# A change to a kernel

A Trainium2 kernel in raw Bass. Each change is traced through the code before it is run; then its result is given, and at the end why.

## The inputs

The reference program's inputs, by name, type and shape:

~~~text
x: float32 [8, 256, 512]
ctx_2048: float32 [8, 256, 512]
L0_xattn_ssm_kernel: float32 [32, 512]
L0_xattn_D: float32 [32]
L0_ffn_gate_w: float32 [16, 512]
L0_ffn_w_gate: float32 [16, 512, 352]
L0_ffn_w_up: float32 [16, 512, 352]
L0_ffn_w_down: float32 [16, 352, 512]
L0_ffn_sw_gate: float32 [512, 704]
L0_ffn_sw_up: float32 [512, 704]
L0_ffn_sw_down: float32 [704, 512]
~~~

## The kernel

This version passes the check below. Parts that the changes do not touch are left out, as marked.

~~~python
import concourse.bass as bass
from concourse import mybir
from contextlib import ExitStack
fp32 = mybir.dt.float32
fp32r = mybir.dt.float32r
bf16 = mybir.dt.bfloat16
int32 = mybir.dt.int32
ALU = mybir.AluOpType
ACT = mybir.ActivationFunctionType
AX = mybir.AxisListType
P = 128
PASSES = ((0, 0), (0, 1), (1, 0))
# ... lines 13 to 15 left out
def xattn_moe_kernel(nc, x, ctx, taps, skip, gate_w, w_gate, w_up, w_down, sw_gate, sw_up, sw_down, out):
    B, ROWS, L = x.shape
    H = taps.shape[0]
    HD = ROWS // H
    E, _, I = w_gate.shape
    IS = sw_gate.shape[1]
    CAP, TOPK, EPS = 256, 4, 1e-5
    T = B * ROWS
    LB = L // P
    GH = 4
    GR = GH * HD
    NG = H // GH
    TR = P // B
    TT = GR // TR
    GT = TT * P
    PAIRS = HD * (HD + 1) // 2
    PW = PAIRS * B
    POFF = [B * sum(HD - d for d in range(s)) for s in range(HD + 1)]
    TW = P + L
    SJ = -(-IS // P)
# ... lines 36 to 42 stand in the diff
    NT = NG * TT
    TE = NT * E
    FAR = float(1 << 20)
# ... lines 46 to 56 left out
    with es:
        def sem(name):
            return es.enter_context(nc.semaphore(name))
# ... lines 60 to 62 left out
        cursor = [arena_base]
        def place(name, shape, dt):
            size = 1
            for n in shape[1:]:
                size *= n
            size = -(-size * (2 if dt == bf16 else 4) // 32) * 32
            t = nc.alloc_sbuf_tensor_at(name, shape, dt, offset=cursor[0])
            cursor[0] += size
            assert cursor[0] <= arena_base + arena_bytes, (name, cursor[0])
            return t
        ident = place("ident", [P, P], fp32)
        same_b = place("same_b", [P, P], bf16)
        before_in_b = place("before_in_b", [P, P], bf16)
# ... lines 76 to 83 stand in the diff
        tok_i = place("tok_i", [P, TE], int32)
        carrier = place("carrier", [P, 3], fp32)
# ... lines 86 to 93 stand in the diff
        xrs = place("xrs", [P, TT], fp32)
        xnm = place("xnm", [P, TT], fp32)
        xnb = place("xnb", [P, TT], fp32)
        tstat = place("tstat", [P, TT, 6], fp32)
        tmv = place("tmv", [P, TT, 2], fp32)
        tve = place("tve", [P, TT], fp32)
        trs = place("trs", [P, TT], fp32)
# ... lines 101 to 107 stand in the diff
        sil = place("sil", [P, 2, CAP], fp32)
        mid = place("mid", [P, 2, CAP], fp32)
        stage_at = cursor[0]
        midh = place("midh", [P, SJ, CAP], fp32r)
        midl = place("midl", [P, SJ, CAP], fp32r)
        ffn_end = cursor[0]
        cursor[0] = stage_at
        sw_raw = place("sw_raw", [P, 2, 2 * IS], fp32)
        cursor[0] = ffn_end
# ... lines 117 to 119 left out
        zone = cursor[0]
        x_t = place("x_t", [P, 3, TT, L], fp32)
        spare_at = cursor[0] - TT * L * 4
# ... lines 123 to 125 left out
        spare_end = cursor[0] - LB * GR * B * 4
# ... lines 127 to 129 left out
        kvh_at = cursor[0]
        kvh = place("kvh", [P, 2, LB, PW], fp32r)
        kvl = place("kvl", [P, 2, LB, PW], fp32r)
        kvl_end = cursor[0]
        for n in range(2):
            cursor[0] = kvh_at + (2 * n + 1) * LB * PW * 4
            kv_more.append(place(f"kv_more{n}", [P, LB, PW], fp32))
        assert cursor[0] == kvl_end
        toep = [place(f"toep{n}", [P, 2, L], fp32r) for n in range(2)]
        oT = place("oT", [P, LB, GR * B], fp32)
        prod_at = cursor[0]
        prod = place("prod", [P, 2, LB, HD * B // 2, HD, 2], fp32)
        cursor[0] = prod_at
        tap_rows = place("tap_rows", [H, L], fp32)
        pad = place("pad", [H, TW], fp32)
        padhl = place("padhl", [H, 2, TW], fp32r)
# ... lines 146 to 151 stand in the diff
        rep = place("rep", [P, NT, PADW], fp32)
        top8 = place("top8", [P, NT, 8], fp32)
        r_max = place("r_max", [P, NT], fp32)
# ... lines 155 to 162 left out
        V = place("V", [P, TE, 6], bf16)
        run_b = place("run_b", [P, TE], bf16)
        tot_b = place("tot_b", [P, TE], bf16)
        assert cursor[0] <= spare_end
        cursor[0] = zone
        VH = place("VH", [P, TE, HALVES, 6], bf16)
        in_half = place("in_half", [P, HALVES, TE], bf16)
        assert cursor[0] <= spare_at
        cursor[0] = spare_end
# ... lines 172 to 183 left out
        slot_rows = place("slot_rows", [P, E, HALVES], int32)
        slot_wts = place("slot_wts", [P, E, HALVES], fp32)
        cursor[0] = shared_at
# ... lines 187 to 193 stand in the diff
            return x1[:, 1, :, :] if piece == LB + 1 else yo[:]
        yb = es.enter_context(nc.psum_tensor("yb", [P, LB, 512], fp32))
        gu = es.enter_context(nc.psum_tensor("gu", [P, 2, 512], fp32))
        mb = es.enter_context(nc.psum_tensor("mb", [P, 2, 512], fp32))
        weighed = [yo, xn]
        egu = [gu[:, 0, :], gu[:, 1, :], yb[:, 3, :]]
# ... lines 200 to 203 left out
        swraw_in = [sem(f"swraw_in{piece}") for piece in range(LB)]
# ... lines 205 to 210 left out
        rows_in = [sem("rows_in0"), sem("rows_in1")]
        added = sem("added")
        consts = sem("consts")
        pad_ok, taps_hl = sem("pad_ok"), sem("taps_hl")
        gate_t, gate_h, gate_l = sem("gate_t"), sem("gate_h"), sem("gate_l")
        sw_h, sw_l = sem("sw_h"), sem("sw_l")
        sw_lp = sem("sw_lp")
        x_pow, t_pow = sem("x_pow"), sem("t_pow")
        x_stat, x_rs, x_nrm = sem("x_stat"), sem("x_rs"), sem("x_nrm")
        c_tr, q_tr = sem("c_tr"), sem("q_tr")
# ... lines 221 to 230 left out
        lgT_ok, lg_tr, lg_ok = sem("lgT_ok"), sem("lg_tr"), sem("lg_ok")
        gu_mm, sil_ok, mid_ok, mid_h, mid_l = sem("gu_mm"), sem("sil_ok"), sem("mid_ok"), sem("mid_h"), sem("mid_l")
# ... lines 233 to 258 left out
        def raw_shared(piece):
            if piece == 2:
                return x1[:].rearrange("p a t l -> p (a t l)")[:, 0:2 * IS]
            return sw_raw[:, piece % 2 if piece < 2 else 0, :]
# ... lines 263 to 269 left out
        def gu_bank(g, i):
            if isinstance(g, int) and g == NG - 1 and i in (2, 3):
                return yb[:, 2 * i - 3, :]
            return gu[:, i % 2, :]
        def by_halves(n):
            return isinstance(n, int) and n in BY_HALVES
        FIRST_HOMES = {1: ((gu, 0), (yb, 0)), 2: ((yb, 2), (gu, 0)), GH: ((gu, 0), (yb, 0)),
# ... lines 277 to 279 left out
        ROUND = [slice(0, TT * (NG - 2)), slice(TT * (NG - 2), NT)]
        def by_tile(t, tiles):
            return t[:].rearrange("p (e n) -> p n e", n=NT)[:, tiles, :]
        def width(tiles):
            return tiles.stop - tiles.start
        block = es.enter_context(nc.Block())
        @block.sync
        def _(sp):
            def load_group(g, parts="cx"):
                for t in range(TT):
                    if "c" in parts:
                        sp.dma_start(c_t[:, t, :], c_g[g, t]).then_inc(ctx_in, 16)
                for t in range(TT):
                    if "x" in parts:
                        sp.dma_start(x_t[:, bass.ds(g % 3, 1), t, :].rearrange("p s l -> p (s l)"),
                                     x_g[g, t]).then_inc(x_in, 16)
            def load_toep(n, k):
                h = toep_dram[n]
                src = bass.AP(h.tensor, h.offset, [[1, P], [TW, 2], [1, L]])
                sp.dma_start(toep[k][:].bitcast(fp32), src).then_inc(toep_in[k], 16)
            def load_first(n):
                h = first_dram[n]
                src = bass.AP(h.tensor, h.offset, [[1, P], [1, L]])
                sp.dma_start(toep[n % 2][:, n // 2, :].bitcast(fp32), src).then_inc(first_in[n], 16)
            def load_shared(piece):
# ... lines 305 to 311 stand in the diff
                        sp.dma_start(raw_down(piece)[0:SK[j], h, :], sw_down[j * P:j * P + SK[j], :])\
                            .then_inc(sd_in[(piece - LB) % 2], 16)
                        if j == SJ - 1:
                            sp.dma_start(raw_down(piece)[REST:2 * REST, h, :], sw_down[j * P:IS, :])\
                                .then_inc(sd_in[(piece - LB) % 2], 16)
            def store(dst_g, src, g, done, signal, count):
                for t in range(TT):
                    wait(sp, done, count + t + 1)
                    sp.dma_start(dst_g[g, t], src[:, t, :]).then_inc(signal, 16)
# ... lines 321 to 335 left out
            load_group(0, parts="c")
            load_group(0, parts="x")
# ... lines 338 to 344 left out
            load_group(1, parts="x")
            sp.wait_ge(c_tr, TT)
            load_group(1, parts="c")
# ... lines 348 to 352 left out
            def load_split_slot(piece):
                sp.wait_ge(sw_h, piece - 1)
                low_done(sp, piece - 2)
                load_shared(piece)
            sp.wait_ge(sw_h, 1)
# ... lines 358 to 369 left out
            sp.wait_ge(sw_h, 3)
# ... lines 371 to 403 left out
            sp.wait_ge(gu_mm, SJ * NG)
# ... lines 405 to 422 left out
        def _(pe):
# ... lines 424 to 441 left out
            def convolve(n, hl, between=None):
# ... lines 443 to 455 left out
                for lb in range(LB):
# ... lines 457 to 462 left out
                    bank, at = home(n, lb // 2)
                    at += lb % 2
                    if whole(n):
                        for m in range(lb + 1):
                            d = (LB - 1 - lb + m) * P
                            last = pe.matmul(bank[:, at, 0:PW], toep[s][:, n // 2, d:d + P].bitcast(fp32),
                                             whole_kv(n)[:, m, :], start=(m == 0), stop=(m == lb))
                        continue
                    steps = [(m, a, b) for m in range(lb + 1) for a, b in PASSES]
                    for i, (m, a, b) in enumerate(steps):
                        d = (LB - 1 - lb + m) * P
                        rhs = (kvh, kvl)[b]
                        last = pe.matmul(bank[:, at, 0:PW], toep[s][:, a, d:d + P], rhs[:, s, m, :],
                                         start=(i == 0), stop=(i == len(steps) - 1))
                last.then_inc(conv, 1)
            def prep_ctx(g):
                pe.wait_ge(ctx_in, 32 * g + 32)
                wait(pe, n_l, TT * (g - 1))
                for t in range(TT):
                    wait(pe, q_ev, TT * (g - 1) + t + 1)
                    transposes(mb[:, t, :], lambda c: c_t[:, t, c * P:(c + 1) * P]).then_inc(c_tr, 1)
            def prep_q(g):
                wait(pe, lg_ok, g - 1)
                for t in range(TT):
                    pe.wait_ge(x_nrm, TT * g + t + 1)
                    pe.wait_ge(k_ev, TT * g + t + 1)
                    transposes(mb[:, t, :], lambda c: xq[:, t, (LB - 1 - c) * P:(LB - c) * P]).then_inc(q_tr, 1)
            def mixed_out(g, nq):
                pe.wait_ge(d_sum, GH * (g + 1))
                for t in range(TT):
                    wait(pe, q_ev, TT * nq + t + 1)
                    last = transposes(mb[:, t, :], lambda c: oT[:, LB - 1 - c, t * P:(t + 1) * P])
                    last.then_inc(o_tr, 1)
            def normalised(g):
                for t in range(TT):
                    pe.wait_ge(t_nrm, TT * g + t + 1)
                    pe.wait_ge(x1_ok, TT * g + t + 1)
                    transposes(mb[:, t, :], lambda c: xn[:, t, c * P:(c + 1) * P]).then_inc(n_tr, 1)
            def router_waits(g):
                pe.wait_ge(lgT_ok, g + 1)
                pe.wait_ge(n_l, TT * g + TT)
# ... lines 504 to 513 stand in the diff
                bank = gu_bank(g, i)
                if isinstance(g, int) and g == 0 and i == 0:
                    pe.wait_ge(sw_h, LB)
# ... lines 517 to 522 left out
                elif isinstance(g, int) and g == NG - 1:
                    if i < 4:
                        pe.wait_ge(d_mul, H)
                    else:
                        pe.wait_ge(mid_ok, SJ * g + i - 3)
                        pe.wait_ge(lgT_ok, g + 1)
                else:
# ... lines 530 to 541 stand in the diff
                    last.then_inc(gu_mm, 1)
            def down(g, tiles=range(TT), chunks=range(-1, SJ - 1)):
                last_chunk = isinstance(g, int) and g == NG - 1
                sums = mb if last_chunk else gu
                later_chunk = isinstance(g, int) and g == NG - 2
                if isinstance(g, int) and g == 0:
                    pe.wait_ge(sw_h, SW_PIECES)
# ... lines 549 to 556 left out
                for t in tiles:
                    cols = slice(t * P, (t + 1) * P)
                    if -1 in chunks:
                        pe.matmul(sums[:, t, :], midh[0:2 * REST, SJ - 1, cols], sd[0:2 * REST, SJ - 1, 0, :],
                                  start=True, stop=False)
                        pe.matmul(sums[:, t, :], midh[0:2 * REST, SJ - 1, cols], sd[0:2 * REST, SJ - 1, 1, :],
                                  start=False, stop=False)
                    for j in chunks:
# ... lines 565 to 572 left out
                        for a, b in PASSES:
                            last = pe.matmul(sums[:, t, :], (midh, midl)[a][:, j, cols], sd[:, j, b, :],
                                             start=False, stop=(j == SJ - 2 and (a, b) == PASSES[-1]))
# ... lines 576 to 617 left out
            pe.wait_ge(gate_l, 1)
# ... lines 619 to 642 left out
            def slots(e):
# ... lines 644 to 646 left out
                for t in range(NT):
                    col = e * NT + t
# ... lines 649 to 661 left out
            def expert_gu(e, k, j):
# ... lines 663 to 671 left out
                for u in range(2):
                    for c in range(LB):
                        for a, b in PASSES:
                            col = u * I + j * P
# ... lines 676 to 743 left out
            last_unit(E - 1, 1)
        @block.scalar
# ... lines 746 to 755 stand in the diff
                    for h in range(2):
                        j = 2 * (piece - LB) + h
                        m = SK[j] if j < SJ - 1 else 2 * REST
                        last = act.activation(sd[0:m, j, 0, :], raw_down(piece)[0:m, h, :], ACT.Copy)
                    last.then_inc(sw_h, 1)
            def norm(dst, src, t, rs, nb, signal):
                act.activation(dst, src, ACT.Identity, bias=nb[:, t:t + 1], scale=rs[:, t:t + 1]).then_inc(signal, 1)
            def norm_q(g, tiles=range(TT)):
                act.wait_ge(x_rs, g + 1)
                for t in tiles:
                    wait(act, q_tr, TT * (g - 1) + t + 1)
                    norm(xq[:, t, ::-1], x_t[:, bass.ds(g % 3, 1), t, :].rearrange("p s l -> p (s l)"), t,
                         xrs, xnb, x_nrm)
            def norm_tokens(g):
# ... lines 770 to 772 left out
                for t in range(TT):
                    norm(xn[:, t, :], x1[:, bass.ds(g % 2, 1), t, :].rearrange("p s l -> p (s l)"), t,
                         trs, tnb, t_nrm)
            def evacuate(dst, g, arrived, signal, free, free_at):
                for t in range(TT):
                    act.wait_ge(arrived, TT * g + t + 1)
                    wait(act, free, free_at)
                    tile = dst[:, bass.ds(g % 2, 1), :, t * P:(t + 1) * P].rearrange("p s c w -> p (s c) w")
                    act.activation(tile, mb[:, t, :].rearrange("p (c w) -> p c w", c=LB), ACT.Copy).then_inc(signal, 1)
            def round_kv(n, s):
                act.wait_ge(kv_m, n)
                if isinstance(n, int) and n == GH + 1:
                    act.wait_ge(conv, n - 2)
                elif not whole(n - 2):
# ... lines 787 to 796 stand in the diff
                wait(act, mid_ok, SJ * g + max(i - 1, 0))
                act.activation(sil[0:m, i % 2, :], gu_bank(g, i)[0:m, 0:GT], ACT.Silu).then_inc(sil_ok, 1)
                if i == 0 and not (isinstance(g, int) and g == NG - 1):
                    keep_logits(g)
            def round_mid(g, i):
                j = ORDER[i]
                m = SK[j]
                act.wait_ge(mid_ok, SJ * g + i + 1)
                wait(act, dn_mm, TT * g)
                act.activation(midh[0:m, j, :], mid[0:m, i % 2, :], ACT.Copy).then_inc(mid_h, 1)
            def round_tokens(g):
                for t in range(TT):
                    act.wait_ge(n_tr, TT * g + t + 1)
                    wait(act, gu_mm, SJ * g)
                    act.activation(xT[:, :, 0, t * P:(t + 1) * P], mb[:, t, :].rearrange("p (c k) -> p c k", c=LB),
# ... lines 812 to 818 stand in the diff
                act.wait_ge(rt, i + 1)
                act.activation(scp[:, tiles, 0:E], rep[:, tiles, 0:E], ACT.Exp).then_inc(rt_exp, 1)
            def steps(g, prep, post, extra=()):
# ... lines 822 to 831 left out
                if not prep:
# ... lines 833 to 837 left out
                if prep:
# ... lines 839 to 845 left out
                if prep and not early:
                    round_kv(GH * g + 4, 0)
                if prep:
# ... lines 849 to 860 left out
                if prep:
# ... lines 862 to 874 left out
            norm_q(0)
            evacuate(qT, 0, q_tr, q_ev, q_tr, 0)
# ... lines 877 to 883 stand in the diff
            norm_q(1)
            round_kv(GH, 0)
# ... lines 886 to 903 left out
            act.activation(tot_b[:].rearrange("p (e n) -> p e n", n=NT),
                           run_b[:].rearrange("p (e n) -> p e n", n=NT)[:, :, NT - 1:NT].broadcast_to([P, E, NT]),
                           ACT.Copy).then_inc(rt_tot, 1)
            def split_w(e, k, c):
                act.wait_ge(raw_in[k], 32 * ((e - k) // 2) + 32 if isinstance(e, int) else e * 16 + (32 - 16 * k))
                wait(act, e_mm, EJ * e - EJ)
                act.activation(ew[k][:, c, 0, :], raw_w[k][:, c, :], ACT.Copy).then_inc(ew_h, 1)
            def split_d(e, k):
                act.wait_ge(rawd_in[k], 32 * ((e - k) // 2) + 32 if isinstance(e, int) else e * 16 + (32 - 16 * k))
                wait(act, e_dn, HALVES * e - HALVES)
                act.activation(ed[k][:, 0:2, 0, :], raw_d[k][:, 0:2, :], ACT.Copy)
                act.activation(ed[k][0:EK[2], 2, 0, :], raw_d[k][0:EK[2], 2, :], ACT.Copy).then_inc(ed_h, 1)
            def weigh(e, k):
# ... lines 917 to 920 left out
                for h in range(HALVES):
                    act.wait_ge(e_dn, HALVES * e + h + 1)
                    wait(act, added, 16 * HALVES * (e - 1))
                    act.activation(weighed[k][:, h, :], mb[:, h, :], ACT.Copy, scale=slot_wts[:, e, h:h + 1]).then_inc(e_ok, 1)
            def round_rows(e, k):
                for h in range(HALVES):
                    act.wait_ge(g_tr, HALVES * e + h + 1)
                    wait(act, e_mm, EJ * e - EJ)
                    act.activation(xgT[k][:, :, 0, h * P:(h + 1) * P],
                                   yb[:, h, :].rearrange("p (c n) -> p c n", c=LB), ACT.Copy).then_inc(g_h, 1)
            def e_silu(e, k, j):
# ... lines 932 to 934 left out
                act.activation(sil[0:m, s, :], egu[j][0:m, 0:CAP], ACT.Silu).then_inc(e_sil, 1)
            def e_round(e, k, j):
# ... lines 937 to 939 left out
                act.activation(midh[0:m, EJ * k + j, :], mid[0:m, s, :], ACT.Copy).then_inc(e_midh, 1)
# ... lines 941 to 972 left out
            act.wait_ge(gu_mm, SJ * NG)
# ... lines 974 to 981 left out
        def _(pool):
# ... lines 983 to 998 left out
            def inverse(rs, nb, ve, nm, steps, ready, count, used, signal):
# ... lines 1000 to 1003 left out
                pool.tensor_tensor(nb[:], nm[:], rs[:], ALU.mult).then_inc(signal, 1)
# ... lines 1005 to 1008 left out
            def pairs(n, g, hl):
# ... lines 1010 to 1016 left out
                to = whole_kv(n) if whole(n) else kv[:, s, :, :]
                src = kT[:, bass.ds(g % 2, 1), :, hl * HD * B:(hl + 1) * HD * B].rearrange("p s c w -> p (s c) w")
                for d in range(HD):
                    w = (HD - d) * B
                    last = pool.tensor_tensor(to[:, :, POFF[d]:POFF[d] + w], src[:, :, 0:w],
                                              src[:, :, d * B:HD * B], ALU.mult)
                last.then_inc(kv_m, 1)
            def low_kv(n, s):
# ... lines 1025 to 1030 left out
                pool.tensor_tensor(kvl[:, s, :, :], kv[:, s, :, :], kvh[:, s, :, :].bitcast(fp32), ALU.subtract)\
                    .then_inc(kv_l, 1)
            def low_mid(g, i):
                j = ORDER[i]
                m = SK[j]
                pool.wait_ge(mid_h, SJ * g + i + 1)
                wait(pool, dn_mm, TT * g)
                pool.tensor_tensor(midl[0:m, j, :], mid[0:m, i % 2, :], midh[0:m, j, :].bitcast(fp32), ALU.subtract)\
# ... lines 1039 to 1047 stand in the diff
                    low_mid(g - 2, 4)
                    low_mid(g - 2, 5)
                if post and not chunk:
# ... lines 1051 to 1058 left out
                if prep and not (post and not chunk):
# ... lines 1060 to 1062 left out
                if prep:
# ... lines 1064 to 1071 left out
                if prep:
                    low_kv(GH * g + 5, 1)
            pool.wait_ge(k_ev, TT)
            for d in range(3, HD):
                w = (HD - d) * B
                last = pool.tensor_tensor(kv[:, 0, :, POFF[d]:POFF[d] + w], kT[:, 0, :, 0:w],
                                          kT[:, 0, :, d * B:HD * B], ALU.mult)
# ... lines 1079 to 1099 left out
            parts = [0]
            def weights(i):
                tiles = ROUND[i]
                w, left = by_tile(wt, tiles), by_tile(wrest, tiles)
                part = lambda c: V[:, :, c:c + 1].rearrange("p (e n) a -> p n (e a)", n=NT)[:, tiles, :]
                def step(ins):
                    parts[0] += 1
                    ins.then_inc(rt_step, 1)
                    pool.wait_ge(rt_step, parts[0])
# ... lines 1109 to 1133 left out
            def scatter(e, k):
# ... lines 1135 to 1137 left out
                for h in range(HALVES):
# ... lines 1139 to 1142 left out
                    pool.indirect_dma_start(out_rows, bass.IndirectOffsetOnAxis(slot_rows[:, e, h:h + 1], 0),
                                            weighed[k][:, h, :], None, bounds_check=T - 1, oob_is_err=False,
                                            compute_op=ALU.add).then_inc(added, 16)
# ... lines 1146 to 1162 left out
        def _(dve):
            links = [0]
            def link(ins):
                links[0] += 1
                ins.then_inc(chain, 1)
                dve.wait_ge(chain, links[0])
# ... lines 1169 to 1177 stand in the diff
                        j = 2 * (piece - LB) + h
                        m = SK[j] if j < SJ - 1 else 2 * REST
                        last = dve.tensor_tensor(sd[0:m, j, 1, :], raw_down(piece)[0:m, h, :],
                                                 sd[0:m, j, 0, :].bitcast(fp32), ALU.subtract)
                    last.then_inc(sw_l, 1)
            def stats(tile, st, mv, ve, nm, signal):
# ... lines 1184 to 1189 left out
                dve.tensor_scalar(nm[:], mv[:, :, 0:1].rearrange("p t a -> p (t a)"), -1.0, None, ALU.mult)
                dve.tensor_scalar(ve[:], mv[:, :, 1:2].rearrange("p t a -> p (t a)"), EPS, None, ALU.add)\
                    .then_inc(signal, 1)
            def x_tile(g, t):
                return x_t[:, bass.ds(g % 3, 1), t, :].rearrange("p s l -> p (s l)")
            def x1_tile(g, t):
                return x1[:, bass.ds(g % 2, 1), t, :].rearrange("p s l -> p (s l)")
# ... lines 1197 to 1201 left out
            def multiply(n, g, hl):
# ... lines 1203 to 1209 left out
                q = qT[:, bass.ds(g % 2, 1), :, hl * HD * B:(hl + 1) * HD * B].rearrange("p s c w -> p (s c) w")
                def blocks(lo, hi, bank=yb, at=0):
# ... lines 1212 to 1229 left out
            def add_up(n, g, hl):
# ... lines 1231 to 1233 left out
                dve.tensor_reduce(oT[:, :, hl * HD * B:(hl + 1) * HD * B].rearrange("p c (a u) -> p c a u", u=2),
                                  prod[:, s, :, :, :, :].rearrange("p c a i u -> p c a u i"), AX.X, ALU.add)\
                    .then_inc(d_sum, 1)
            def add_x(g):
                if isinstance(g, int) and g == 0:
                    low_done(dve, 2)
                for t in range(TT):
                    dve.wait_ge(o_tr, TT * g + t + 1)
                    wait(dve, dn_ok, TT * (g - 1))
                    dve.tensor_tensor(x1_tile(g, t), mb[:, t, ::-1], x_tile(g, t), ALU.add).then_inc(x1_ok, 1)
# ... lines 1244 to 1247 left out
            def low_tokens(g):
                for t in range(TT):
                    dve.wait_ge(n_h, TT * g + t + 1)
                    wait(dve, gu_mm, SJ * g)
                    cols = slice(t * P, (t + 1) * P)
                    dve.tensor_tensor(xT[:, :, 1, cols], mb[:, t, :].rearrange("p (c n) -> p c n", c=LB),
                                      xT[:, :, 0, cols].bitcast(fp32), ALU.subtract).then_inc(n_l, 1)
            def middle(g, i):
                m = SK[ORDER[i]]
                dve.wait_ge(sil_ok, SJ * g + i + 1)
                wait(dve, mid_h, SJ * g + max(i - 1, 0))
                last_group = isinstance(g, int) and g == NG - 1
# ... lines 1260 to 1266 stand in the diff
                wait(dve, dn_mm, TT * g)
                dve.tensor_tensor(midh[REST:2 * REST, SJ - 1, :], mid[0:REST, 0, :],
                                  midh[0:REST, SJ - 1, :].bitcast(fp32), ALU.subtract).then_inc(rest_l, 1)
            def low_mid(g, i):
# ... lines 1271 to 1273 left out
                dve.tensor_tensor(midl[:, j, :], mid[:, i % 2, :], midh[:, j, :].bitcast(fp32), ALU.subtract)\
                    .then_inc(last_l, 1)
            def chunk_sum(g, tiles=range(TT)):
                for t in tiles:
                    dve.wait_ge(dn_mm, TT * g + t + 1)
                    wait(dve, out_out, 16 * TT * g)
                    sums = mb if isinstance(g, int) and g == NG - 1 else gu
                    dve.tensor_tensor(yo[:, t, :], sums[:, t, :], x1_tile(g, t), ALU.add).then_inc(dn_ok, 1)
# ... lines 1282 to 1288 stand in the diff
                                  ALU.subtract).then_inc(rt, 1)
            def start_round_one():
                dve.wait_ge(c_tr, TT * NG)
                dve.wait_ge(q_tr, TT * NG)
                dve.wait_ge(kv_m, GH * (NG - 1) - 1)
                dve.memset(scp[:, :, E:PADW], -1.0)
                dve.memset(reset[:], 1.0)
                scores(0)
            def slot_columns():
                col = lambda c: V[:, :, c:c + 1].rearrange("p c a -> p (c a)")
                dve.tensor_scalar(col(0), reset[:], 0.0, row_f[:, 1:2], ALU.mult, ALU.add)
                dve.tensor_scalar(col(1), tok_i[:], row_f[:, 2:3], None, ALU.add)
                link(dve.memset(col(2), 1.0))
                link(dve.memset(reset[:].rearrange("p (e n) -> p e n", n=NT)[:, :, 0:1], 0.0))
            def find(i):
                tiles = ROUND[i]
                dve.wait_ge(rt_exp, i + 1)
                for t in range(tiles.start, tiles.stop):
                    last = dve.max(top8[:, t, :], scp[:, t, :])
                link(last)
            def choose(i):
                tiles = ROUND[i]
                dve.tensor_reduce(r_sum[:, tiles], top8[:, tiles, 0:TOPK], AX.X, ALU.add)
                link(dve.memset(top8[:, tiles, TOPK:8], -1.0))
                for t in range(tiles.start, tiles.stop):
                    last = dve.match_replace(rep[:, t, :], top8[:, t, :], scp[:, t, :], -2.0)
                link(last)
                link(dve.tensor_tensor(by_tile(chosen_b, tiles), rep[:, tiles, 0:E], scp[:, tiles, 0:E],
                                       ALU.not_equal))
            def rates(i):
                tiles = ROUND[i]
                link(dve.tensor_reduce(r_all[:, tiles], scp[:, tiles, 0:E], AX.X, ALU.add))
                link(dve.scalar_tensor_tensor(out=r_sum[:, tiles], in0=r_all[:, tiles], scalar=1e-20,
                                              in1=r_sum[:, tiles], op0=ALU.mult, op1=ALU.add))
                dve.reciprocal(r_rec[:, tiles], r_sum[:, tiles]).then_inc(rt_go, 1)
                dve.wait_ge(rt_go, i + 1)
            def ranks():
                dve.tensor_tensor_scan(run_b[:], reset[:], chosen_b[:], 0.0, ALU.mult, ALU.add).then_inc(rt_c, 1)
            def rank_of(first, last):
                cols = slice(first * NT, last * NT)
                dve.wait_ge(rt_mm, 1)
                link(dve.scalar_tensor_tensor(out=rank[:, cols], in0=yb[:, 0, cols], scalar=1.0, in1=chosen_b[:, cols],
                                              op0=ALU.add, op1=ALU.mult))
            def places(first, last):
                cols = slice(first * NT, last * NT)
                link(dve.tensor_scalar(upper[:, cols], rank[:, cols], float(P + 1), None, ALU.is_ge))
                dve.scalar_tensor_tensor(out=rank_in[:, cols], in0=upper[:, cols], scalar=-float(P), in1=rank[:, cols],
                                         op0=ALU.mult, op1=ALU.add)
                dve.scalar_tensor_tensor(out=in_half[:, 0, cols], in0=rank[:, cols], scalar=1.0, in1=upper[:, cols],
                                         op0=ALU.is_ge, op1=ALU.subtract)
                link(dve.scalar_tensor_tensor(out=in_half[:, 1, cols], in0=rank[:, cols], scalar=float(CAP),
                                              in1=upper[:, cols], op0=ALU.is_le, op1=ALU.mult))
            def values(first, last):
                cols = slice(first * NT, last * NT)
                for h in range(HALVES):
                    end = dve.tensor_tensor(VH[:, cols, h, :], V[:, cols, :],
                                            in_half[:, h, cols].unsqueeze(2)
                                            .broadcast_to([P, cols.stop - cols.start, 6]), ALU.mult)
                end.then_inc(vals_ok, 1)
# ... lines 1348 to 1358 stand in the diff
                    chunk_sum(g - 2, [0])
                add_up(GH * g, g, 0)
# ... lines 1361 to 1366 left out
                for hl in range(1, GH):
                    multiply(GH * g + hl, g, hl)
                    if post:
                        middle(g - 1, 2 * hl - 2)
# ... lines 1371 to 1378 stand in the diff
                        middle(g - 1, 2 * hl - 1)
                    if prep and post and hl == 1:
# ... lines 1381 to 1384 left out
                    if not prep and hl == 1:
# ... lines 1386 to 1390 left out
            link(dve.tensor_copy(pad[:, 0:L], tap_rows[:, ::-1]))
            dve.tensor_tensor(pad[:, L - 1:L], pad[:, L - 1:L], skip_t[:], ALU.add).then_inc(pad_whole, 1)
            dve.wait_ge(pad_whole, 1)
            link(dve.tensor_copy(padhl[:, 0, :], pad[:]))
            dve.tensor_tensor(padhl[:, 1, :], pad[:], padhl[:, 0, :].bitcast(fp32), ALU.subtract).then_inc(taps_hl, 1)
            prep_stats(0)
            dve.wait_ge(k_ev, TT)
            for d in range(3):
                w = (HD - d) * B
                last = dve.tensor_tensor(kv[:, 0, :, POFF[d]:POFF[d] + w], kT[:, 0, :, 0:w],
                                         kT[:, 0, :, d * B:HD * B], ALU.mult)
# ... lines 1402 to 1404 left out
            link(dve.tensor_scalar(row_i[:, 2:3], row_i[:, 0:1], B.bit_length() - 1, None, ALU.logical_shift_right))
            link(dve.tensor_copy(row_f[:], row_i[:]))
            dve.tensor_scalar(later_row[:], col_i[:], row_f[:, 0:1], None, ALU.is_gt)
            dve.tensor_scalar(earlier_b[:], colmod_i[:], row_f[:, 1:2], None, ALU.is_gt)
            link(dve.tensor_scalar(same_b[:], colmod_i[:], row_f[:, 1:2], None, ALU.is_equal))
            dve.tensor_scalar(iota_c[:], col_i[:], 1.0, None, ALU.add)
            link(dve.tensor_tensor(before_in_b[:], same_b[:], later_row[:], ALU.mult))
            link(dve.tensor_tensor(own_b[:], before_in_b[:], same_b[:], ALU.subtract))
# ... lines 1413 to 1432 left out
            def decode(e, k):
# ... lines 1434 to 1438 left out
                col = lambda i: slot_f[:, :, i:i + 1].rearrange("p h a -> p (h a)")
                dve.scalar_tensor_tensor(out=slot_a[:], in0=col(0), scalar=float(ROWS), in1=col(1),
                                         op0=ALU.mult, op1=ALU.add).then_inc(dec[0], 1)
                dve.tensor_reduce(slot_wts[:, e, :], slot_f[:, :, 3:6], AX.X, ALU.add)
                dve.wait_ge(dec[0], e + 1)
                dve.scalar_tensor_tensor(out=slot_b[:], in0=col(2), scalar=-FAR, in1=slot_a[:],
                                         op0=ALU.mult, op1=ALU.add).then_inc(dec[1], 1)
                dve.wait_ge(dec[1], e + 1)
                dve.tensor_scalar(slot_rows[:, e, :], slot_b[:], FAR, None, ALU.add).then_inc(sl_ok, 1)
                dve.engine_nop().then_inc(dec[2], 1)
            def low_w(e, k, c):
                dve.wait_ge(ew_h, LB * e + c + 1)
                wait(dve, e_mm, EJ * e - EJ)
                dve.tensor_tensor(ew[k][:, c, 1, :], raw_w[k][:, c, :], ew[k][:, c, 0, :].bitcast(fp32),
                                  ALU.subtract).then_inc(ew_l, 1)
            def low_rows(e, k):
                for h in range(HALVES):
# ... lines 1456 to 1458 left out
                    dve.tensor_tensor(xgT[k][:, :, 1, cols], yb[:, h, :].rearrange("p (c n) -> p c n", c=LB),
                                      xgT[k][:, :, 0, cols].bitcast(fp32), ALU.subtract).then_inc(g_l, 1)
# ... lines 1461 to 1467 left out
            def e_low(e, k, j):
# ... lines 1469 to 1471 left out
                dve.tensor_tensor(midl[0:m, EJ * k + j, :], mid[0:m, s, :],
                                   midh[0:m, EJ * k + j, :].bitcast(fp32), ALU.subtract).then_inc(e_midl, 1)
            def low_d(e, k):
# ... lines 1475 to 1478 left out
                dve.tensor_tensor(ed[k][0:EK[2], 2, 1, :], raw_d[k][0:EK[2], 2, :],
                                   ed[k][0:EK[2], 2, 0, :].bitcast(fp32), ALU.subtract).then_inc(ed_l, 1)
# ... lines 1481 to 1572 left out
~~~

## The check

Each version is built for the chip and then run in the instruction-level simulator with its race detector on. The run must end, and the outputs must be finite and agree with the reference within bounds. A version can fail by a data race, a semaphore race, a deadlock, NaN or inf, wrong values, a read of memory that it has not written, or a refusal by the build. The simulator fills memory that was never written with NaN and refuses most reads of bytes that still belong to an earlier tile. The race detector takes semaphore waits and drains, with what follows from them, as order. Queue order serves between TensorE's matmuls and transposes, except in the row-tile case below; on another engine it does not order a compute instruction's write after an earlier compute instruction's read, whatever the distance. It also counts as data races, when nothing orders them, two engines on one PSUM bank and 32-partition quadrant, reads included; two matmuls from different row tiles of one tiling mode into one bank and quadrant; and two Pool instructions in which different Q7 cores both read or both write the same 16 partitions, the cores being counted from each operand's start partition. A wait on an engine's compute instruction covers its earlier compute instructions. Most reads of SBUF or PSUM bytes last written under another tensor's name are refused, padding included.

## Change 1, to the kernel above

~~~diff
--- before.py
+++ after.py
@@ -36,7 +36,7 @@
     SK = [min(P, IS - j * P) for j in range(SJ)]
     ORDER = [SJ - 1] + list(range(SJ - 1))
     REST = SK[-1]
-    UP = IS + E
+    UP = IS + REST
     EJ = -(-I // P)
     EK = [min(P, I - j * P) for j in range(EJ)]
     HALVES = CAP // P
@@ -76,8 +76,6 @@
         own_b = place("own_b", [P, P], bf16)
         earlier_b = place("earlier_b", [P, P], bf16)
         later_row = place("later_row", [P, P], bf16)
-        col_i = place("col_i", [P, P], int32)
-        colmod_i = place("colmod_i", [P, P], int32)
         row_i = place("row_i", [P, 3], int32)
         row_f = place("row_f", [P, 3], fp32)
         iota_c = place("iota_c", [P, P], bf16)
@@ -86,8 +84,8 @@
         carrier_d = place("carrier_d", [P, 2], fp32)
         warm = place("warm", [P, 1], fp32)
         half_neg = place("half_neg", [P, TT], fp32)
-        logits = place("logits", [P, NG, TT * E], fp32)
-        lgT = place("lgT", [P, GT], fp32)
+        logits = place("logits", [P, NG, TT * 2 * E], fp32)
+        lgT = place("lgT", [2 * E, GT], fp32)
         xstat = place("xstat", [P, TT, 6], fp32)
         xmv = place("xmv", [P, TT, 2], fp32)
         xve = place("xve", [P, TT], fp32)
@@ -101,7 +99,8 @@
         tnm = place("tnm", [P, TT], fp32)
         tnb = place("tnb", [P, TT], fp32)
         shared_at = cursor[0]
-        sw = place("sw", [P, LB, 2, UP + IS], fp32r)
+        sw = place("sw", [P, LB, 2, 2 * IS + E], fp32r)
+        gate_hl = place("gate_hl", [P, LB, 2 * E], fp32r)
         sd = place("sd", [P, SJ, 2, L], fp32r)
         xT_at = cursor[0]
         xT = place("xT", [P, LB, 2, GT], fp32r)
@@ -146,6 +145,8 @@
         skip_t = place("skip_t", [H, 1], fp32)
         cursor[0] = xT_at
         gate_rows = place("gate_rows", [E, L], fp32)
+        col_i = place("col_i", [P, P], int32)
+        colmod_i = place("colmod_i", [P, P], int32)
         PADW = E + 8
         cursor[0] = spare_at
         scp = place("scp", [P, NT, PADW], fp32)
@@ -187,7 +188,7 @@
         raw_w = [raw_w0, place("raw_w1", [P, LB, 2 * I], fp32)]
         raw_d = [raw_d0, place("raw_d1", [P, EJ, L], fp32)]
         ew = [ew0, place("ew1", [P, LB, 2, 2 * I], fp32r)]
-        assert cursor[0] <= shared_at + LB * 2 * (UP + IS) * 4
+        assert cursor[0] <= shared_at + LB * 2 * (2 * IS + E) * 4
         ed = [ed0, place("ed1", [P, EJ, 2, L], fp32r)]
         xgT = [xT, place("xgT1", [P, LB, 2, CAP], fp32r)]
         def raw_down(piece):
@@ -305,7 +306,8 @@
                 if piece < LB:
                     rows = slice(piece * P, (piece + 1) * P)
                     sp.dma_start(raw_shared(piece)[:, 0:IS], sw_gate[rows, :]).then_inc(swraw_in[piece], 16)
-                    sp.dma_start(raw_shared(piece)[:, IS:2 * IS], sw_up[rows, :]).then_inc(swraw_in[piece], 16)
+                    sp.dma_start(raw_shared(piece)[:, IS:UP], sw_up[rows, IS - REST:IS]).then_inc(swraw_in[piece], 16)
+                    sp.dma_start(raw_shared(piece)[:, UP:2 * IS], sw_up[rows, 0:IS - REST]).then_inc(swraw_in[piece], 16)
                 else:
                     for h in range(2):
                         j = 2 * (piece - LB) + h
@@ -504,10 +506,9 @@
                 if not isinstance(g, int) or g < NG - 1:
                     pe.wait_ge(k_ev, TT * g + TT * 2)
             def router(g):
-                at = SK[-1]
                 for t in range(TT):
-                    last = pe.transpose(mb[:, 1, t * E:(t + 1) * E], lgT[at:at + E, t * P:(t + 1) * P],
-                                        ident[at:at + E, at:at + E])
+                    last = pe.transpose(mb[:, 1, t * 2 * E:(t + 1) * 2 * E], lgT[:, t * P:(t + 1) * P],
+                                        ident[0:2 * E, 0:2 * E])
                 last.then_inc(lg_tr, 1)
             def gate_up(g, i, parts=range(2)):
                 j = ORDER[i]
@@ -530,12 +531,23 @@
                     wait(pe, mid_ok, SJ * g + i - 1)
                     if i == TT:
                         pe.wait_ge(lgT_ok, g + 1)
+                if j == SJ - 1:
+                    for c in range(LB):
+                        for b in range(2):
+                            last = pe.matmul(bank[0:2 * E, GT:2 * GT], gate_hl[:, c, :], xT[:, c, b, :],
+                                             start=(c == 0 and b == 0), stop=(c == LB - 1 and b == 1))
+                    for c in range(LB):
+                        for a, b in PASSES:
+                            last = pe.matmul(bank[0:2 * REST, 0:GT], sw[:, c, a, IS - REST:UP], xT[:, c, b, :],
+                                             start=(c == 0 and (a, b) == PASSES[0]),
+                                             stop=(c == LB - 1 and (a, b) == PASSES[-1]))
+                    last.then_inc(gu_mm, 1)
+                    return
                 for u in parts:
-                    m = SK[j] + (E if j == SJ - 1 and u == 0 else 0)
                     for c in range(LB):
                         for a, b in PASSES:
                             col = u * UP + j * P
-                            last = pe.matmul(bank[0:m, u * GT:(u + 1) * GT], sw[:, c, a, col:col + m],
+                            last = pe.matmul(bank[:, u * GT:(u + 1) * GT], sw[:, c, a, col:col + P],
                                              xT[:, c, b, :], start=(c == 0 and (a, b) == PASSES[0]),
                                              stop=(c == LB - 1 and (a, b) == PASSES[-1]))
                 if 1 in parts:
@@ -746,10 +758,9 @@
         def _(act):
             def split_shared(piece):
                 if piece < LB:
-                    act.wait_ge(swraw_in[piece], 32)
+                    act.wait_ge(swraw_in[piece], 48)
                     raw = raw_shared(piece)
-                    act.activation(sw[:, piece, 0, 0:IS], raw[:, 0:IS], ACT.Copy)
-                    act.activation(sw[:, piece, 0, UP:UP + IS], raw[:, IS:2 * IS], ACT.Copy).then_inc(sw_h, 1)
+                    act.activation(sw[:, piece, 0, 0:2 * IS], raw[:], ACT.Copy).then_inc(sw_h, 1)
                 else:
                     act.wait_ge(sd_in[(piece - LB) % 2], 32 * ((piece - LB) // 2 + 1)
                                 + (16 if piece == SW_PIECES - 1 else 0))
@@ -787,10 +798,9 @@
                     act.wait_ge(conv, n - 1)
                 act.activation(kvh[:, s, :, :], kv[:, s, :, :], ACT.Copy).then_inc(kv_h, 1)
             def keep_logits(g):
-                m = REST
                 act.wait_ge(gu_mm, SJ * g + 1)
                 wait(act, lg_tr, g)
-                act.activation(lgT[m:m + E, :], gu[m:m + E, 0, 0:GT], ACT.Copy).then_inc(lgT_ok, 1)
+                act.activation(lgT[:], gu[0:2 * E, 0, GT:2 * GT], ACT.Copy).then_inc(lgT_ok, 1)
             def silu(g, i):
                 m = SK[ORDER[i]]
                 act.wait_ge(gu_mm, SJ * g + i + 1)
@@ -812,7 +822,7 @@
                                    ACT.Copy).then_inc(n_h, 1)
             def keep_scores(g):
                 act.wait_ge(lg_tr, g + 1)
-                act.activation(logits[:, bass.ds(g, 1), :].rearrange("p a e -> p (a e)"), mb[:, 1, 0:TT * E],
+                act.activation(logits[:, bass.ds(g, 1), :].rearrange("p a e -> p (a e)"), mb[:, 1, 0:TT * 2 * E],
                                ACT.Copy).then_inc(lg_ok, 1)
             def exponents(i):
                 tiles = ROUND[i]
@@ -877,7 +887,7 @@
             evacuate(kT, 1, c_tr, k_ev, kv_m, 0)
             split_shared(0)
             act.wait_ge(gate_t, 1)
-            act.activation(sw[:, :, 0, IS:UP], mb[:, 0, 0:LB * E].rearrange("p (c e) -> p c e", c=LB),
+            act.activation(gate_hl[:, :, 0:E], mb[:, 0, 0:LB * E].rearrange("p (c e) -> p c e", c=LB),
                            ACT.Copy).then_inc(gate_h, 1)
             split_shared(1)
             split_shared(2)
@@ -1039,9 +1049,8 @@
                     .then_inc(mid_l, 1)
             def split_shared(piece):
                 pool.wait_ge(sw_h, piece + 1)
-                for to, at in ((0, 0), (UP, IS)):
-                    last = pool.tensor_tensor(sw[:, piece, 1, to:to + IS], raw_shared(piece)[:, at:at + IS],
-                                              sw[:, piece, 0, to:to + IS].bitcast(fp32), ALU.subtract)
+                last = pool.tensor_tensor(sw[:, piece, 1, 0:2 * IS], raw_shared(piece)[:],
+                                              sw[:, piece, 0, 0:2 * IS].bitcast(fp32), ALU.subtract)
                 last.then_inc(sw_lp, 1)
             def steps(g, prep, post, chunk):
                 if chunk:
@@ -1169,9 +1178,8 @@
             def split_shared(piece):
                 dve.wait_ge(sw_h, piece + 1)
                 if piece < LB:
-                    for to, at in ((0, 0), (UP, IS)):
-                        last = dve.tensor_tensor(sw[:, piece, 1, to:to + IS], raw_shared(piece)[:, at:at + IS],
-                                                 sw[:, piece, 0, to:to + IS].bitcast(fp32), ALU.subtract)
+                    last = dve.tensor_tensor(sw[:, piece, 1, 0:2 * IS], raw_shared(piece)[:],
+                                                 sw[:, piece, 0, 0:2 * IS].bitcast(fp32), ALU.subtract)
                     last.then_inc(sw_l, 1)
                 else:
                     for h in range(2):
@@ -1260,7 +1268,8 @@
                 wait(dve, mid_l, (SJ - 1) * g + (min(max(i - 2, 0), 1) if last_group else max(i - 2, 0)))
                 if i == 2:
                     dve.wait_ge(rest_l, g + 1)
-                dve.tensor_tensor(mid[0:m, i % 2, :], sil[0:m, i % 2, :], gu_bank(g, i)[0:m, GT:2 * GT], ALU.mult)\
+                up = gu_bank(g, i)[REST:2 * REST, 0:GT] if i == 0 else gu_bank(g, i)[:, GT:2 * GT]
+                dve.tensor_tensor(mid[0:m, i % 2, :], sil[0:m, i % 2, :], up, ALU.mult)\
                     .then_inc(mid_ok, 1)
             def low_rest(g):
                 dve.wait_ge(mid_h, SJ * g + 1)
@@ -1282,7 +1291,9 @@
             def scores(i):
                 tiles = ROUND[i]
                 dve.wait_ge(lg_ok, tiles.stop // TT)
-                src = logits[:].rearrange("p g (t e) -> p (g t) e", e=E)[:, tiles, :]
+                parts = logits[:].rearrange("p g (t h e) -> p (g t) e h", h=2, e=E)[:, tiles, :, :]
+                src = rep[:, tiles, 0:E]
+                link(dve.tensor_reduce(src, parts, AX.X, ALU.add))
                 link(dve.tensor_reduce(r_max[:, tiles], src, AX.X, ALU.max))
                 dve.tensor_tensor(rep[:, tiles, 0:E], src,
                                   r_max[:, tiles].unsqueeze(2).broadcast_to([P, width(tiles), E]),
@@ -1348,11 +1359,11 @@
             def steps(g, prep, post, chunk, extra=()):
                 if chunk:
                     add_x(g - 1)
-                if not prep:
-                    start_round_one()
                 if post and not chunk:
                     add_x(g - 1)
                 multiply(GH * g, g, 0)
+                if not prep:
+                    start_round_one()
                 if post and not chunk:
                     low_tokens(g - 1)
                 if chunk:
@@ -1371,8 +1382,8 @@
                     add_up(GH * g + hl, g, hl)
                     if isinstance(g, int) and g == 0 and hl == 1:
                         dve.wait_ge(gate_h, 1)
-                        dve.tensor_tensor(sw[:, :, 1, IS:UP], mb[:, 0, 0:LB * E].rearrange("p (c e) -> p c e", c=LB),
-                                          sw[:, :, 0, IS:UP].bitcast(fp32), ALU.subtract).then_inc(gate_l, 1)
+                        dve.tensor_tensor(gate_hl[:, :, E:2 * E], mb[:, 0, 0:LB * E].rearrange("p (c e) -> p c e", c=LB),
+                                          gate_hl[:, :, 0:E].bitcast(fp32), ALU.subtract).then_inc(gate_l, 1)
                     if post and hl == 1:
                         low_rest(g - 1)
                     if post:
~~~

### Trace

1. Hunks in order.
- `UP` changes from `IS + E` to `IS + REST`.
- `col_i` and `colmod_i` leave the permanent area and are placed after `gate_rows` at `xT_at`.
- `logits` doubles, and `lgT` becomes `[2*E, GT]`.
- `sw` is `2*IS+E` wide, and `gate_hl` is new between `sw` and `sd`. The expert assert is rewritten.
- `load_shared` issues three DMAs per piece, and `swraw_in` is awaited at 48.
- `router` transposes 2E rows. `gate_up` gets a branch for the last chunk.
- The splits on ACT, Pool and DVE become one instruction each. `keep_logits`, `keep_scores` and the gate splits are retargeted.
- `middle` takes `up` from partitions `REST:2*REST` for i=0.
- `scores` adds a reduction over h into `rep`.
- `start_round_one` moves behind `add_x` and `multiply(GH*g)`.

2. Columns of `sw`. Does every `up` column land where it is read? Raw columns are [0,IS) gate, [IS,IS+REST) the last REST of up, and [UP,2IS) up 0..IS-REST. For j<SJ-1, u=1 reads `UP + j*P` for P columns. At j=0 that is up 0..127. At j=SJ-2 the end is UP+(SJ-1)*P = IS+REST+IS-REST = 2*IS. For u=0 it is j*P, plain gate. The last chunk reads `IS - REST:UP`, which is REST gate columns followed by REST up columns. Each DMA has equal widths on both sides: REST, then IS-REST. Closed.

3. Size of `sw`. The old width was UP+IS = 2*IS+E and the new one is 2*IS+E, so the expert assert keeps its number. The tail of E columns is no longer written, and no printed line reads it.

4. Semaphore 48. Each piece below LB has its own `swraw_in[piece]`, with three increments of 16. `act.wait_ge(swraw_in[piece], 48)` needs all of them, which is the full count for three DMAs. Pool and DVE start from `sw_h`, behind ACT. ACT now increments `sw_h` on its only write. Closed.

5. Last chunk on PE. The logits group writes `bank[0:2E, GT:2GT]`: LB·2 matmuls, one start and one stop. The second group writes `bank[0:2*REST, 0:GT]`. Its start clears written-bits over the bank's touched quadrants, but by the Trainium skill's PSUM page only bits are cleared, not data, and the logits group is already complete. No accumulation is interrupted. Numerically row e holds high gate·(x hi + x lo) and row E+e holds low gate·(x hi + x lo), so their sum is at least as complete as three passes. `gu_mm` gets one increment. Could `parts` be split for i=0, incrementing twice? The call sites are left out. No printed line calls it so.

6. PSUM sharing of gu bank 0. `silu` for i=0 increments `sil_ok`, and then ACT runs `keep_logits(g)`, reading `gu[0:2*E, 0, GT:2*GT]`. DVE `middle(g,0)` waits only for `sil_ok` and reads `gu_bank(g,0)[REST:2*REST, 0:GT]`. Nothing orders these two, and reads against reads collide in one quadrant. The question is whether the quadrants overlap. REST was a start partition for `lgT[at:at+E]` as a PE operand and `2*REST` fits in 128, so REST is 32 or 64. DVE reads quadrant 1, or quadrants 2 and 3. ACT reads up to 2E. They are disjoint exactly when 2E <= REST. E comes from `w_gate.shape`. The old code read ACT at `REST:REST+E` and DVE at `0:REST`, also disjoint, and the new placement of up at REST mirrors that. `rank_of` reads TE columns from one bank, so NT*E <= 512. Group NG-1 must not live in x_t slot 2, because `scp` overwrites it during that group; this fits NG=8 and NT=16, giving E <= 32. With E=16 either REST is safe; with E=32 only REST=64 is. It stays a condition, probably met.

7. Release of that bank. For i=2 PE waits `mid_ok` SJ*g+1 (middle 0) and `lgT_ok` g+1. In the last group, i=2 and 3 go to yb, and i=4 waits `mid_ok` SJ*g+1 and `lgT_ok`. Both readers are covered.

8. Legality of `middle`. `sil[0:REST]` is in SBUF at 0, `up` is in PSUM at REST, and the output is at 0. There is one PSUM tensor input and only one SBUF tensor input, so the two-SBUF quadrant rule in the Trainium skill's VectorE page does not apply. Lane counts are REST each. For i>=1, m is 128 and the full bank slice matches. Silu takes rows 0:REST, which are gate. Closed.

9. Router. `lgT` is [2E, GT], fully written by ACT from 2E rows. The transpose gives [P,2E], at columns t*2E of `mb[:,1]`. With TT=2 that is 4E <= 128 columns, inside the bank. `ident[0:2E,0:2E]` matches. `keep_scores` copies TT*2*E into a row of the same width. `lgT` is rewritten after `wait(act, lg_tr, g)`. `router_waits` has `lgT_ok`.

10. `gate_hl`. ACT writes [0:E] and raises `gate_h`. DVE waits `gate_h`, writes [E:2E] and raises `gate_l`. PE waits `gate_l` at 617, before the group steps. Later `ed1` may cover these bytes. Its expert work belongs to the stage behind `gu_mm` SJ*NG, which covers the last `gate_hl` read. The shift of `sd` only gives `ed1` and `xgT1` more room.

11. `col_i`, `colmod_i`. `gate_rows` takes 2048 bytes with L=512, and the two take 512 each, so 3072 of xT's 8192. Who overwrites them? `round_tokens(0)` writes xT after `n_tr`, which follows `x1_ok`, raised by DVE `add_x(0)`. The DVE reads (`later_row`, `earlier_b`, `same_b`, `iota_c`) come in the setup before that and are followed by links. A wait on a later DVE instruction covers them. The Pool writers are left out. xT is fully rewritten by ACT and DVE before PE reads it. Closed on the printed lines.

12. `scores`. `(t h e)` splits 2E per tile, so (g t) merges with stride 2E, e has stride 1 and h has stride E. The reduction over h gives [P, tiles, E] into `rep`, linked. Then comes the max, linked, then an in-place subtract with identical patterns. The extra link counts itself. `rep` is first written after the same waits as before. It may cover x_t slot 2, last used by group 5 and read by `add_x(5)` one step earlier, with DVE waits in between.

13. Moving `start_round_one`. Could ACT block in `exponents(0)` on `rt` 1 while DVE's `multiply(GH*(NG-1))` needs ACT? That pair's round is `round_kv(GH*g + 4, 0)` in the previous step, so it is already issued. `add_x(g-1)` needs `o_tr`, from `d_sum` of the earlier group and `q_ev`. `norm_tokens` on ACT needs no multiply. Lines 833-837 are left out, so ACT's exact place is unseen, but the printed dependencies form no cycle. `lg_ok` 6 was already implied by `q_tr` 16 through `prep_q(7)`.

14. Space. Growth is 32E for `gate_hl` plus 4·TE for `logits`, less 1024. For E=16 that is about 512 bytes net. The arena total cannot be formed.

15. Weighing. No certain fault is found. The riskiest new access is ACT's `gu[0:2*E, 0, GT:2*GT]` beside DVE's `gu_bank(g, i)[REST:2*REST, 0:GT]`, closed by the quadrant split at REST if 2E <= REST. A bank conflict would come first if it were not. The second risk is the moved `start_round_one`. The forecast is a pass.

Verdict before the run: it passes the check (chance of passing: 74 in 100).

### Result

The version passed the check. It also gave the right result on a Trainium2 chip.

## Why change 1 passed

A near version failed with a data race:

~~~text
PsumBankConflict: PSUM bank conflict (core 0): Activation READ(gu) and the earlier PE WRITE(gu) both use PSUM bank 4, partitions 0-31, and nothing orders them: the earlier instruction is PE instruction #2392 and engine Activation is only synchronized with PE instructions through #2380.
Prior Instruction I-2241 :  PE Matmult out=[dt.float32@gu_set:[[1024, 128], [1, 256]]] in=[dt.float32r@xT_80_set+1536:[[2048, 128], [1, 256]], dt.float32r@sw_77_set+10608:[[11392, 128], [1, 128]]] start_tensor_calc=False stop_tensor_calc=True tile_size=(128, 128) tile_position=(0, 0)  update:S[gu_mm]++1
[cut]
~~~

From that version to this one:

~~~diff
--- before.py
+++ after.py
@@ -215,5 +215,4 @@
         pad_ok, taps_hl = sem("pad_ok"), sem("taps_hl")
         gate_t, gate_h, gate_l = sem("gate_t"), sem("gate_h"), sem("gate_l")
-        lo_mm = sem("lo_mm")
         sw_h, sw_l = sem("sw_h"), sem("sw_l")
         sw_lp = sem("sw_lp")
@@ -538,5 +537,4 @@
                             last = pe.matmul(bank[0:2 * E, GT:2 * GT], gate_hl[:, c, :], xT[:, c, b, :],
                                              start=(c == 0 and b == 0), stop=(c == LB - 1 and b == 1))
-                    last.then_inc(lo_mm, 1)
                     for c in range(LB):
                         for a, b in PASSES:
@@ -801,5 +799,5 @@
                 act.activation(kvh[:, s, :, :], kv[:, s, :, :], ACT.Copy).then_inc(kv_h, 1)
             def keep_logits(g):
-                act.wait_ge(lo_mm, g + 1)
+                act.wait_ge(gu_mm, SJ * g + 1)
                 wait(act, lg_tr, g)
                 act.activation(lgT[:], gu[0:2 * E, 0, GT:2 * GT], ACT.Copy).then_inc(lgT_ok, 1)
~~~

Two matmul groups now share gu bank 0 for the last chunk: logits in columns `GT:2*GT` on partitions `0:2 * E`, then gate and up in `0:GT` on `0:2 * REST`. The easiest break is ACT copying the logits, whose own group has finished, while PE still writes the other columns. The check forbids two engines on one bank and 32-partition quadrant unordered, whatever the columns; the PSUM page of the Trainium skill says the same of the chip.

What holds is `act.wait_ge(gu_mm, SJ * g + 1)` in `keep_logits`. The increment sits on the last matmul of the second group, so a wait on it covers both groups.

The near version waited for `lo_mm`, raised after the logits group. Its message has ACT reading gu on partitions 0-31 against PE #2392, synchronized only through #2380. The 12 instructions between are LB times three passes, 4·3, and the named matmul updates `gu_mm`. For groups before the last, `silu` waits for `gu_mm` ahead of `keep_logits`, so the unguarded call is likely the last group's, whose site is left out.

ACT's read beside DVE's `[REST:2*REST, 0:GT]` is also safe. The printed `sw` row of 11392 elements gives 2·IS+E = 1424, and the 128 output partitions give REST = 64. The operand's offset, 10608 = 7·1424 + IS − REST, gives IS = 704 and so E = 16, so ACT stays in quadrant 0 and DVE in quadrants 2 and 3.

The trace in hindsight. No step's conclusion is false, but these details are. Step 6 says that ACT runs `keep_logits(g)` right after `silu` for i=0, yet the printed `if` excludes group NG-1, whose call is left out. It also says that `middle(g,0)` waits only for `sil_ok`, yet it has waits on `mid_h` and `mid_l` too, which cover only earlier work and do not order it after `keep_logits`. Step 10 puts the `gate_l` wait at line 617, and it is line 618. Steps 5 and 6 came nearest to the fault. Step 5 saw two groups in one bank and one `gu_mm` increment, but tested only the written-bits. Step 6 tested ACT against DVE and not ACT against the second PE group, which is what the near version hit; `keep_logits`' own wait on `gu_mm` was never quoted, so the closing argument is incomplete. Step 6's condition 2E <= REST, left as "probably met", is settled by the message's shapes: 32 <= 64. Its sizes for NG and E were inferred. Steps 5, 11 and 13 rested partly on left-out call sites, Pool writers and ACT's place in the last step, and step 14 could form no arena total; the pass settles these for the simulator, and the chip run gave the right result.

To carry over. When two matmul groups are put into one PSUM bank, check that each reader on another engine waits for the last matmul of whichever group writes its quadrant last, not just for the group whose columns it reads, unless the later group itself waits for that reader.
